# A change to a kernel

A Trainium2 kernel in raw Bass. Each change is traced through the code before it is run; then its result is given, and at the end why.

## The inputs

From the reference program:

~~~python
kernel_name = 'mk_metaformer_d2_conv_nhwc128_02ee6d'
~~~

The reference program's inputs, by name, type and shape:

~~~text
x: float32 [1, 256, 256, 128]
L0_conv_ln_scale: float32 [128]
L0_conv_ln_bias: float32 [128]
L0_conv_Wq: float32 [128, 128]
L0_conv_Wk: float32 [128, 128]
L0_conv_Wv: float32 [128, 128]
L0_conv_Wb: float32 [128, 4]
L0_conv_Wg: float32 [128, 128]
L0_conv_Wo: float32 [128, 128]
L0_ffn_W: float32 [128, 128]
L0_ffn_V: float32 [128, 128]
L0_ffn_gamma: float32 [128]
L0_ffn_beta: float32 [128]
L1_conv_ln_w: float32 [128]
L1_conv_ln_b: float32 [128]
L1_conv_W1: float32 [256, 256]
L1_conv_b1: float32 [256]
L1_conv_W2: float32 [64, 64]
L1_conv_b2: float32 [64]
L1_conv_W3: float32 [4, 4]
L1_conv_b3: float32 [4]
L1_conv_We: float32 [128, 128]
L1_conv_be: float32 [128]
L1_ffn_router_w: float32 [128, 8]
L1_ffn_router_b: float32 [8]
L1_ffn_expert_w: float32 [8, 128, 128]
L1_ffn_expert_b: float32 [8, 128]
~~~

## The kernel

This version passes the check below. Parts that the changes do not touch are left out, as marked.

~~~python
from contextlib import ExitStack
import numpy as np
import concourse.bass as bass
from concourse import mybir
F32 = mybir.dt.float32
F32R = mybir.dt.float32r
I32 = mybir.dt.int32
ACT = mybir.ActivationFunctionType
ALU = mybir.AluOpType
AX = mybir.AxisListType
P = 128
ROWS = 256
COLS = 256
TOK = ROWS * COLS
NT = COLS // P
HEADS, DH = 4, 32
EXPERTS = 8
EPS_LN, EPS_LNC, EPS_BN = 1e-5, 1e-6, 1e-5
TWICE_MUL, TWICE_ADD = 1.0 + EPS_LN, EPS_LN * EPS_LNC
SEG = 64
WARM = 16
LANES = TOK // SEG
G = 2
BATCH = G * P
NB = LANES // BATCH
STEPS = WARM + SEG
BLK = 16
NBLK = SEG // BLK
TOL = 2.0 ** -20
def need(engine, sem, rows, per=1):
    if isinstance(rows, int):
        if rows > 0:
            engine.wait_ge(sem, min(rows, ROWS) * per)
    else:
        engine.wait_ge(sem, rows * per if per > 1 else rows)
def settle(engine, passed):
    engine.sem_inc(passed, 1)
def inside(row, count=ROWS):
    return not isinstance(row, int) or 0 <= row < count
def pipeline(engine, body, first, last, loop_from, loop_to, unroll):
    for k in range(first, loop_from):
        body(k, k % unroll)
    with engine.Fori(0, (loop_to - loop_from) // unroll) as turn:
        for u in range(unroll):
            body(turn * unroll + (loop_from + u), (loop_from + u) % unroll)
    for k in range(loop_to, last):
        body(k, k % unroll)
QR = 4
QT = QR * NT
def norm_pass(nc, io, zt_d, bias_d):
    ctx = ExitStack()
    with ctx:
        def sb(name, shape, dt=F32):
            return ctx.enter_context(nc.sbuf_tensor(name, shape, dt))
        def sem(name):
            return ctx.enter_context(nc.semaphore(name))
        ident = sb("ident0", [P, P])
# ... lines 58 to 68 left out
        psT = [ctx.enter_context(nc.psum_tensor(f"psT0_{i}", [P, 2, 512], F32)) for i in range(2)]
        psB = [ctx.enter_context(nc.psum_tensor(f"psB0_{i}", [P, 512], F32)) for i in range(2)]
        w_in, setup, passed_pool, passed_dve = sem("w_in0"), sem("setup0"), sem("passed_pool0"), sem("passed_dve0")
# ... lines 72 to 81 left out
        def upto(engine, s, n, per=1):
            need(engine, s, min(n, N0) if isinstance(n, int) else n, per)
        block = ctx.enter_context(nc.Block())
        @block.sync
        def _(sp):
            for dst, src in ((ident[:], io["ident"]), (wb[:], io["WbPad"]), (ln_cols[:], io["ln_cols"])):
                sp.dma_start(dst, src).then_inc(w_in, 16)
            def body(m, u):
                if inside(m + 3, N0):
                    upto(sp, xh_s, m)
                    sp.dma_start(x_t[(u + 3) % 4][:], x_v[m + 3]).then_inc(x_in[(u + 3) % 4], 16)
                if inside(m, N0):
                    upto(sp, zt_s, m + 1)
                    sp.dma_start(zt_v[m], zt[u % 2][:]).then_inc(zt_out[u % 2], 16)
                    upto(sp, b_s, m + 1)
                    for r in range(QR):
                        sp.dma_start(b_v[m, r], bias[u % 2][DH * r:DH * r + HEADS, :]).then_inc(b_out[u % 2], 16)
            pipeline(sp, body, FIRST - 1, LAST, LOOP0, LOOP1, U)
            for u in range(2):
                sp.wait_ge(zt_out[u], 16 * N0 // 2)
                sp.wait_ge(b_out[u], 16 * QR * N0 // 2)
        @block.gpsimd
        def _(pool):
            pool.memset(mhalf[:], -0.5).then_inc(setup, 1)
            pool.wait_ge(setup, 1)
            def body(m, u):
                b = u % 2
                if inside(m + 2, N0):
                    upto(pool, mv_s, m + 3)
                    upto(pool, rs_s, m + 2)
                    settle(pool, passed_pool)
                    pool.tensor_scalar(v[:], mv[b][:, :, 1], TWICE_MUL, TWICE_ADD, ALU.mult, ALU.add).then_inc(v_s, 1)
                    upto(pool, v_s, m + 3)
                    upto(pool, xh_s, m + 1)
                    pool.tensor_tensor(rs[b][:], v[:], mhalf[:], ALU.pow).then_inc(rs_s, 1)
            pipeline(pool, body, FIRST, LAST, LOOP0, LOOP1, U)
        @block.vector
        def _(dve):
            def body(m, u):
                b, q = u % 2, (u + 2) % 4
                if inside(m + 2, N0):
                    dve.wait_ge(x_in[q], (m + 2 - q) * 4 + 16)
                    upto(dve, mv_s, m + 2)
                    for t in range(QT):
                        last = dve.bn_stats(stat[:, t, :], x_t[q][:, t, :])
                    last.then_inc(stat_s, 1)
                if inside(m, N0):
                    upto(dve, b_mm, m + 1)
                    upto(dve, b_out[b], m - b, 16 * QR // 2)
                    dve.tensor_scalar(bias[b][:], psB[b][:, 0:COLS], -1.0, None, ALU.mult).then_inc(b_s, 1)
                if inside(m + 2, N0):
                    upto(dve, stat_s, m + 3)
                    upto(dve, v_s, m + 1)
                    upto(dve, xh_s, m + 1)
                    settle(dve, passed_dve)
                    for t in range(QT):
                        last = dve.bn_aggr(mv[b][:, t, :], stat[:, t, :])
                    last.then_inc(mv_s, 1)
                    upto(dve, rs_s, m + 3)
                    upto(dve, mv_s, m + 3)
                    upto(dve, tr_mm, m + 1)
                    for t in range(QT):
                        last = dve.tensor_scalar(xh[b][:, t, :], x_t[q][:, t, :], mv[b][:, t, 0:1], rs[b][:, t:t + 1],
                                                 ALU.subtract, ALU.mult)
                    last.then_inc(xh_s, 1)
            pipeline(dve, body, FIRST, LAST, LOOP0, LOOP1, U)
        @block.scalar
        def _(act):
            act.wait_ge(w_in, 48)
            def body(m, u):
                a = (u + 1) % 2
                if inside(m + 1, N0):
                    upto(act, tr_mm, m + 2)
                    upto(act, zt_out[a], m + 1 - a, 8)
                    upto(act, b_mm, m)
                    for i in range(2):
                        last = act.activation(zt[a][:, i * 512:(i + 1) * 512], psT[a][:, i, :], ACT.Identity,
                                              bias=ln_cols[:, 1:2], scale=ln_cols[:, 0:1])
                    last.then_inc(zt_s, 1)
            pipeline(act, body, FIRST, LAST, LOOP0, LOOP1, U)
        @block.tensor
        def _(pe):
            pe.wait_ge(w_in, 48)
            def body(m, u):
                a = (u + 1) % 2
                if inside(m + 1, N0):
                    upto(pe, xh_s, m + 2)
                    upto(pe, zt_s, m)
                    for t in range(QT):
                        last = pe.transpose(psT[a][:, t // 4, (t % 4) * P:(t % 4 + 1) * P], xh[a][:, t, :], ident[:])
                    last.then_inc(tr_mm, 1)
                if inside(m, N0):
                    upto(pe, zt_s, m + 1)
                    upto(pe, b_s, m - 1)
                    for r in range(QR):
                        last = pe.matmul(psB[u % 2][DH * r:DH * (r + 1), 0:COLS], wb[:],
                                         zt[u % 2][:, r * COLS:(r + 1) * COLS], start=True, stop=True)
                    last.then_inc(b_mm, 1)
            pipeline(pe, body, FIRST, LAST, LOOP0, LOOP1, U)
def attention_pass(nc, io, zt_d, bias_d, t1_d, wx_d, bn_sb):
    ctx = ExitStack()
    with ctx:
        def sb(name, shape, dt=F32):
            return ctx.enter_context(nc.sbuf_tensor(name, shape, dt))
        def ps(name, shape):
            return ctx.enter_context(nc.psum_tensor(name, shape, F32))
        def sem(name):
            return ctx.enter_context(nc.semaphore(name))
        w_s = sb("w_s", [P, 4, P])
        wo_s = sb("wo_s", [P, P])
        wt_s = sb("wt_s", [P, P])
        ident = sb("ident", [P, P])
        half = sb("half", [P, DH])
        mhalf = sb("mhalf", [P, NT])
# ... lines 196 to 222 left out
        psT = [ps(f"psT{i}", [P, 512]) for i in range(2)]
# ... lines 224 to 226 left out
        w_in, setup_d, pad_out, passed_pool, passed_dve = (
            sem(n) for n in ("w_in", "setup_d", "pad_out", "passed_pool", "passed_dve"))
# ... lines 229 to 244 left out
        UNITS = 4
        block = ctx.enter_context(nc.Block())
        @block.sync
        def _(sp):
            loads = [(w_s[:, i, :], io[n]) for i, n in enumerate(("Wq", "Wk", "Wv", "Wg"))]
            loads += [(wo_s[:], io["Wo"]), (wt_s[:], io["WT"]), (ident[:], io["ident"])]
            loads += [(bias[:, t], bias_d[t * P:(t + 1) * P]) for t in range(NT)]
            for dst, src in loads:
                sp.dma_start(dst, src).then_inc(w_in, 16)
            sp.wait_ge(setup_d, 3)
            sp.dma_start(wx_d[:, 0:WARM], pad[:]).then_inc(pad_out, 16)
            def body(k, u):
                if inside(k + 3):
                    need(sp, vg_mm, k)
                    sp.dma_start(zT[(u + 3) % 4][:], z_v[k + 3]).then_inc(z_in[(u + 3) % 4], 16)
                if inside(k + 1):
                    need(sp, t1_s, k - 2)
                    sp.dma_start(x_t[(u + 1) % 4][:], x_v[k + 1]).then_inc(x_in[(u + 1) % 4], 16)
                if inside(k - 3):
                    need(sp, wx_s, k - 2)
                    sp.dma_start(wx_v[k - 3], wx[(u - 3) % 2][:]).then_inc(wx_out[(u - 3) % 2], 16)
                if inside(k - 2):
                    need(sp, t1_s, k - 1)
                    sp.dma_start(t1_v[k - 2], t1[u % 2][:]).then_inc(t1_out[u % 2], 16)
            pipeline(sp, body, FIRST - 2, LAST, LOOP0, LOOP1, U)
            sp.wait_ge(pad_out, 16)
            for u in range(2):
                sp.wait_ge(t1_out[u], 16 * ROWS // 2)
                sp.wait_ge(wx_out[u], 16 * ROWS // 2)
        @block.gpsimd
        def _(pool):
            pool.memset(mhalf[:], -0.5).then_inc(setup_d, 1)
            pool.memset(half[:], 0.5).then_inc(setup_d, 1)
            pool.memset(pad[:], 0.0).then_inc(setup_d, 1)
            pool.wait_ge(setup_d, 3)
            def body(k, u):
                a, b = (u + 1) % 2, u % 2
                if inside(k - 1):
                    need(pool, rtotal_s, k)
                    need(pool, rt_mm, k - 2)
                    pool.tensor_tensor(
                        spread[a][:].rearrange("p t (h d) -> p (t h) d", h=HEADS),
                        rtotal[a][:].unsqueeze(2).to_broadcast([P, NT * HEADS, DH]),
                        half[:].unsqueeze(1).to_broadcast([P, NT * HEADS, DH]), ALU.mult).then_inc(spread_s, 1)
                if inside(k - 2):
                    need(pool, mv2_s, k - 1)
                    need(pool, rs2_s, k - 3)
                    settle(pool, passed_pool)
                    pool.tensor_scalar(v2[b][:], mv2[b][:, :, 1], 1.0, EPS_LN, ALU.mult, ALU.add).then_inc(v2_s, 1)
                    need(pool, v2_s, k - 1)
                    need(pool, yh_s, k - 3)
                    pool.tensor_tensor(rs2[b][:], v2[b][:], mhalf[:], ALU.pow).then_inc(rs2_s, 1)
            pipeline(pool, body, FIRST, LAST, LOOP0, LOOP1, U)
        @block.vector
        def _(dve):
            dve.wait_ge(w_in, 9 * 16)
            def body(k, u):
# ... lines 302 to 354 left out
                if inside(k - 1):
# ... lines 356 to 361 left out
                    need(dve, out_mm, k - 2)
                    dve.tensor_tensor(og[a][:], gated[a][:], psO[:, COLS:2 * COLS], ALU.mult).then_inc(og_s, 1)
            pipeline(dve, body, FIRST, LAST, LOOP0, LOOP1, U)
            dve.wait_ge(wstat_s, ROWS)
            dve.bn_aggr(bn_sb[:, 0:2], wx_stat[:].rearrange("p r s -> p (r s)")).then_inc(wstat_s, 1)
        @block.scalar
        def _(act):
            def body(k, u):
                a, b = (u + 1) % 2, u % 2
                if inside(k):
                    for n in range(UNITS):
                        act.wait_ge(score_s, k * UNITS + n + 1)
                        need(act, tr_mm, k - 1, UNITS)
                        need(act, rtotal_s, k - 1)
                        for t in range(NT):
                            last = act.activation(prob[b][:, t, n, :], score[b][:, t, n, :], ACT.Exp,
                                                  bias=least[b][:, t, n:n + 1], scale=-1.0,
                                                  accum_out=total[b][:, t * HEADS + n:t * HEADS + n + 1])
                        last.then_inc(prob_s, 1)
                if inside(k + 1):
                    need(act, qk_mm, k + 2)
                    need(act, s_mm, k, UNITS)
                    act.activation(qT[a][:], psQK[:, 0:COLS], ACT.Identity, scale=-(DH ** -0.5))
                    act.activation(kT[a][:], psQK[:, COLS:2 * COLS], ACT.Identity).then_inc(qk_s, 1)
                if inside(k):
                    need(act, vg_mm, k + 1)
                    need(act, pv_mm, k - 1)
                    need(act, gated_s, k - 1)
                    act.activation(vv[b][:].rearrange("p t c -> p (t c)"), psVG[:, 0:COLS], ACT.Identity)
                    act.activation(th[b][:], psVG[:, COLS:2 * COLS], ACT.Tanh, scale=0.5).then_inc(vg_s, 1)
                if inside(k - 2):
                    need(act, yT_mm, k - 1)
                    need(act, wx_mm, k - 3)
                    act.activation(yT[b][:], psM[:, 0:COLS], ACT.Identity).then_inc(yT_s, 1)
                    need(act, wx_mm, k - 1)
                    need(act, wstat_s, k - 3)
                    need(act, wx_out[b], k - 2 - b, 8)
                    act.activation(wx[b][:], psM[:, COLS:2 * COLS], ACT.Identity).then_inc(wx_s, 1)
            pipeline(act, body, FIRST, LAST, LOOP0, LOOP1, U)
        @block.tensor
        def _(pe):
            pe.wait_ge(w_in, 9 * 16)
            def body(k, u):
# ... lines 405 to 433 left out
                if inside(k + 1):
# ... lines 435 to 437 left out
                    pe.matmul(psQK[:, 0:COLS], w_s[:, 0, :], zT[q][:], start=True, stop=True)
                    pe.matmul(psQK[:, COLS:2 * COLS], w_s[:, 1, :], zT[q][:], start=True, stop=True).then_inc(qk_mm, 1)
                if inside(k):
                    need(pe, vg_s, k)
                    for j in range(NT):
                        pe.matmul(psVG[:, j * P:(j + 1) * P], zT[u % 4][:, j * P:(j + 1) * P], w_s[:, 2, :],
                                  start=True, stop=True)
                    pe.matmul(psVG[:, COLS:2 * COLS], w_s[:, 3, :], zT[u % 4][:], start=True, stop=True).then_inc(vg_mm, 1)
                if inside(k - 1):
                    need(pe, probT_s, k, UNITS)
# ... lines 448 to 462 left out
                        last = pe.transpose(psO[:, COLS + t * P:COLS + (t + 1) * P], spread[a][:, t, :], ident[:])
                    last.then_inc(rt_mm, 1)
                if inside(k - 2):
                    need(pe, yT_s, k - 1)
                    pe.matmul(psM[:, COLS:2 * COLS], wt_s[:], yT[b][:], start=True, stop=True).then_inc(wx_mm, 1)
            pipeline(pe, body, FIRST, LAST, LOOP0, LOOP1, U)
def recurrence_pass(nc, io, t1_d, wx_d, t2_d, bn_sb):
    ctx = ExitStack()
    with ctx:
        def sb(name, shape, dt=F32):
            return ctx.enter_context(nc.sbuf_tensor(name, shape, dt))
        def ps(name, shape):
            return ctx.enter_context(nc.psum_tensor(name, shape, F32))
        def sem(name):
            return ctx.enter_context(nc.semaphore(name))
        vt_s = sb("vt_s", [P, P])
        ident = sb("ident_r", [P, P])
# ... lines 480 to 486 left out
        wxb = [sb(f"wxb{i}", [P, WARM + BATCH * SEG]) for i in range(2)]
        y = [sb(f"y{g}", [P, BLK, P]) for g in range(G)]
        pre = [sb(f"pre{g}", [P, 2, P]) for g in range(G)]
        t1b = [[sb(f"t1b{g}{i}", [P, BLK, P]) for i in range(2)] for g in range(G)]
        warm_mask = sb("warm_mask", [P, LANES])
        end_mask = sb("end_mask", [P, 1])
        starts = sb("starts", [P, LANES])
        ends = sb("ends", [P, 1 + LANES])
        guess = [sb(f"guess{g}", [P, P]) for g in range(G)]
        off = sb("off", [P, LANES])
        off2 = sb("off2", [P, LANES])
        off_max = sb("off_max", [P, 1])
        off_bad = sb("off_bad", [P, 1])
        ones = sb("ones_r", [P, 1])
        again = sb("again", [1, 1], I32)
        psY = [ps(f"psY{g}", [P, 512]) for g in range(G)]
        psT = [[ps(f"psT{g}{i}", [P, 4, P]) for i in range(2)] for g in range(G)]
        psF = ps("psF", [P, 512])
        c_in, c_ready, bn_c, bn_p = sem("c_in"), sem("c_ready"), sem("bn_c"), sem("bn_p")
        wx_in = [sem(f"wx_in{i}") for i in range(2)]
        wx_free = sem("wx_free")
        mm = [sem(f"mm{g}") for g in range(G)]
        pre_s = [sem(f"pre_s{g}") for g in range(G)]
        y_s = [sem(f"y_s{g}") for g in range(G)]
        guess_s = [sem(f"guess_s{g}") for g in range(G)]
        start_s = [sem(f"start_s{g}") for g in range(G)]
        begin_s = [sem(f"begin_s{g}") for g in range(G)]
        end_s = sem("end_s")
        tr = [sem(f"tr{g}") for g in range(G)]
        t2_s = [sem(f"t2_s{g}") for g in range(G)]
        t1_in = [[sem(f"t1_in{g}{i}") for i in range(2)] for g in range(G)]
        t2_out = [[sem(f"t2_out{g}{i}") for i in range(2)] for g in range(G)]
        off_s, bad_s, sum_mm, again_s, seen = sem("off_s"), sem("bad_s"), sem("sum_mm"), sem("again_s"), sem("seen")
        passed_r = {e: sem("passed_" + e + "2") for e in ("sp", "act", "pe", "dve")}
        CREDIT_OUT, CREDIT_T2 = 16, 2
        t1_v = t1_d.rearrange("(b g p k s) c -> b g k p s c", g=G, p=P, k=NBLK, s=BLK)
        t2_v = t2_d.rearrange("(b g p k s) c -> b g k p s c", g=G, p=P, k=NBLK, s=BLK)
        block = ctx.enter_context(nc.Block())
        def passes(engine, one_pass, passed):
            with engine.register("n_pass") as n_pass, engine.register("go_on") as go_on:
                engine.reg_mov(n_pass, 0)
                engine.reg_mov(go_on, 1)
                with engine.While(lambda: go_on):
                    n = engine.snap(n_pass)
                    one_pass(n)
                    engine.wait_ge(again_s, n + 1)
                    settle(engine, passed)
                    engine.reg_load(go_on, again[0:1, 0:1])
                    engine.drain().then_inc(seen, 1)
                    engine.reg_add(n_pass, n_pass, 1)
        @block.sync
        def _(sp):
            for dst, src in ((vt_s[:], io["VT"]), (ident[:], io["ident"]), (gb[:], io["bn_cols"])):
                sp.dma_start(dst, src).then_inc(c_in, 16)
            for g in range(G):
                for i in range(2):
                    sp.nop().then_inc(t2_out[g][i], CREDIT_OUT)
            def one_pass(n):
                def load_t1(b, k, g):
                    sp.wait_ge(t2_out[g][k % 2], (n * NB + b) * (8 * NBLK) + (k // 2) * 16 + CREDIT_OUT)
                    sp.dma_start(t1b[g][k % 2][:], t1_v[b, g, k]).then_inc(t1_in[g][k % 2], 16)
                with sp.Fori(0, NB // 2) as pair:
                    for i in range(2):
                        b = pair * 2 + i
                        sp.wait_ge(wx_free, n * NB + b + 1)
                        sp.dma_start(wxb[i][:], wx_d[:, bass.ds(b * (BATCH * SEG), WARM + BATCH * SEG)]
                                     ).then_inc(wx_in[i], 16)
                        for k in range(2):
                            for g in range(G):
                                load_t1(b, k, g)
                        for k in range(NBLK):
                            for g in range(G):
                                sp.wait_ge(t2_s[g], ((n * NB + b) * NBLK + (k + 1)) * 4 + CREDIT_T2)
                                sp.dma_start(t2_v[b, g, k], t1b[g][k % 2][:]).then_inc(t2_out[g][k % 2], 16)
                            if k + 2 < NBLK:
                                for g in range(G):
                                    load_t1(b, k + 2, g)
                for g in range(G):
                    for i in range(2):
                        sp.wait_ge(t2_out[g][i], (n + 1) * (NB * NBLK * 8) + CREDIT_OUT)
            passes(sp, one_pass, passed_r["sp"])
        @block.gpsimd
        def _(pool):
            pool.memset(mhalf[:], -0.5).then_inc(bn_p, 1)
            pool.tensor_scalar(var_e[:], bn_sb[:, 1:2], 1.0, EPS_BN, ALU.mult, ALU.add).then_inc(bn_p, 1)
            pool.wait_ge(bn_p, 2)
            pool.tensor_tensor(rstd[:], var_e[:], mhalf[:], ALU.pow).then_inc(bn_p, 1)
        @block.vector
        def _(dve):
            dve.nop().then_inc(wx_free, 2)
            for g in range(G):
                dve.nop().then_inc(t2_s[g], CREDIT_T2)
            dve.memset(ones[:], 1.0)
            dve.memset(warm_mask[:], 1.0).then_inc(bn_c, 1)
            dve.memset(end_mask[:], 0.0)
            dve.memset(ends[:], 0.0).then_inc(bn_c, 1)
# ... lines 583 to 588 left out
            dve.wait_ge(bn_p, 3)
            dve.tensor_tensor(bn_a[:], gb[:, 0:1], rstd[:], ALU.mult).then_inc(bn_c, 1)
            dve.wait_ge(bn_c, 4)
            dve.tensor_tensor(am[:], bn_a[:], bn_sb[:, 0:1], ALU.mult).then_inc(bn_c, 1)
            dve.wait_ge(bn_c, 5)
            dve.tensor_tensor(bn_b[:], gb[:, 1:2], am[:], ALU.subtract).then_inc(c_ready, 1)
            dve.wait_ge(c_ready, 1)
            def one_pass(n):
                with dve.Fori(0, NB // 2) as pair:
                    for i in range(2):
# ... lines 599 to 601 left out
                        wv = wxb[i][:]
                        dve.wait_ge(wx_in[i], n * (NB // 2 * 16) + pair * 16 + 16)
                        def step(s, j, g, now):
                            dve.wait_ge(mm[g], base + now + 1)
                            dve.scalar_tensor_tensor(
                                pre[g][:, j % 2, :],
                                wv[:, bass.ds(s + g * P * SEG, P, SEG)] if not isinstance(s, int)
                                else wv[:, s + g * P * SEG:s + g * P * SEG + (P - 1) * SEG + 1:SEG],
                                bn_a[:, 0:1], psY[g][:, 0:P], ALU.mult, ALU.add).then_inc(pre_s[g], 1)
                        for j in range(WARM):
                            for g in range(G):
                                step(j, j, g, j)
                        for g in range(G):
                            lanes = bass.ds(b * BATCH + g * P, P)
                            dve.wait_ge(y_s[g], base + WARM)
                            dve.tensor_tensor(guess[g][:], y[g][:, BLK - 1, :], warm_mask[:, lanes],
                                              ALU.mult).then_inc(guess_s[g], 1)
                        for g in range(G):
                            lanes = bass.ds(b * BATCH + g * P, P)
                            dve.wait_ge(guess_s[g], nb + 1)
                            dve.scalar_tensor_tensor(starts[:, lanes], ends[:, lanes], end_mask[:, 0:1], guess[g][:],
                                                     ALU.mult, ALU.add).then_inc(start_s[g], 1)
                        for g in range(G):
                            lanes = bass.ds(b * BATCH + g * P, P)
                            dve.wait_ge(start_s[g], nb + 1)
                            dve.tensor_scalar(y[g][:, BLK - 1, :], starts[:, lanes], 1.0, None,
                                              ALU.mult).then_inc(begin_s[g], 1)
                        with dve.Fori(0, NBLK // 2) as k2:
                            for ki in range(2):
                                k = k2 * 2 + ki
                                for g in range(G):
                                    dve.wait_ge(t1_in[g][ki], nb * (8 * NBLK) + k2 * 16 + 16)
                                for j in range(BLK):
                                    for g in range(G):
                                        step(k * BLK + (WARM + j), j, g, k * BLK + (WARM + j))
                                    if j % 4 == 1 and j > 4:
                                        add_states(nb, k, ki, (j - 5) // 4)
                                add_states(nb, k, ki, 3)
                        for g in range(G):
                            dve.wait_ge(y_s[g], base + STEPS)
                            last = dve.tensor_scalar(ends[:, bass.ds(b * BATCH + g * P + 1, P)], y[g][:, BLK - 1, :], 1.0,
                                                     None, ALU.mult)
                        last.then_inc(wx_free, 1)
                dve.wait_ge(wx_free, (n + 1) * NB + 2)
                dve.tensor_tensor(off[:], starts[:], ends[:, 0:LANES], ALU.subtract).then_inc(off_s, 1)
                dve.wait_ge(off_s, n * 3 + 1)
                dve.tensor_tensor(off2[:], off[:], off[:], ALU.mult).then_inc(off_s, 1)
                dve.wait_ge(off_s, n * 3 + 2)
                dve.tensor_reduce(off_max[:], off2[:], AX.X, ALU.max).then_inc(off_s, 1)
                dve.wait_ge(off_s, n * 3 + 3)
                dve.tensor_scalar(off_bad[:], off_max[:], TOL * TOL, None, ALU.is_gt).then_inc(bad_s, 1)
                dve.memset(warm_mask[:], 0.0)
                dve.memset(end_mask[:], 1.0)
                dve.wait_ge(sum_mm, n + 1)
                dve.tensor_copy(again[0:1, 0:1], psF[0:1, 0:1]).then_inc(again_s, 1)
                dve.wait_ge(seen, n * 4 + 3)
            def add_states(nb, k, ki, quad):
                for g in range(G):
                    dve.wait_ge(tr[g], (nb * NBLK + k) * 4 + quad + 1)
                    part = t1b[g][ki][:, 4 * quad:4 * quad + 4, :]
                    dve.tensor_tensor(part, psT[g][quad % 2][:], part, ALU.add).then_inc(t2_s[g], 1)
            passes(dve, one_pass, passed_r["dve"])
        @block.scalar
        def _(act):
            act.wait_ge(c_ready, 1)
            def one_pass(n):
                with act.Fori(0, NB) as b:
                    base = (n * NB + b) * STEPS
                    with act.Fori(0, STEPS, BLK) as s0:
                        for j in range(BLK):
                            for g in range(G):
                                act.wait_ge(pre_s[g], base + s0 + (j + 1))
                                act.activation(y[g][:, j, :], pre[g][:, j % 2, :], ACT.Sigmoid,
                                               bias=bn_b[:, 0:1]).then_inc(y_s[g], 1)
            passes(act, one_pass, passed_r["act"])
        @block.tensor
        def _(pe):
            pe.wait_ge(c_in, 48)
            pe.wait_ge(bn_c, 3)
            def one_pass(n):
                with pe.Fori(0, NB) as b:
                    nb = n * NB + b
                    base = nb * STEPS
                    def step(j, g):
                        pe.matmul(psY[g][:, 0:P], vt_s[:], y[g][:, (j - 1) % BLK, :], start=True,
                                  stop=True).then_inc(mm[g], 1)
                    def transposes(k, quad):
                        for g in range(G):
                            pe.wait_ge(t2_s[g], (nb * NBLK + k) * 4 + quad + 1)
                            for q in range(4):
                                last = pe.transpose(psT[g][quad % 2][:, q, :], y[g][:, 4 * quad + q, :], ident[:])
                            last.then_inc(tr[g], 1)
                    pe.wait_ge(wx_free, nb + 2)
                    for j in range(WARM):
                        for g in range(G):
                            if j:
                                pe.wait_ge(y_s[g], base + j)
                            step(j, g)
                    with pe.Fori(0, NBLK) as k:
                        for j in range(BLK):
                            for g in range(G):
                                if j == 0:
                                    pe.wait_ge(begin_s[g], nb + 1)
                                pe.wait_ge(y_s[g], base + k * BLK + (WARM + j))
                                step(j, g)
                            if j % 4 == 0 and j:
                                transposes(k, j // 4 - 1)
                        for g in range(G):
                            pe.wait_ge(y_s[g], base + k * BLK + (WARM + BLK))
                        transposes(k, 3)
                pe.wait_ge(bad_s, n + 1)
                pe.matmul(psF[0:1, 0:1], off_bad[:], ones[:], start=True, stop=True).then_inc(sum_mm, 1)
            passes(pe, one_pass, passed_r["pe"])
HALVES = 2
WID = 4
TILES = HALVES * WID
NM = ROWS // WID
FOLDED = 4
ROUTE, GAP = 15, 8
SUMS = 3
FX = 16
def mixer_pass(nc, io, t2_d, out_d):
    ctx = ExitStack()
    with ctx:
        def sb(name, shape, dt=F32):
            return ctx.enter_context(nc.sbuf_tensor(name, shape, dt))
        def ps(name, shape):
            return ctx.enter_context(nc.psum_tensor(name, shape, F32))
        def sem(name):
            return ctx.enter_context(nc.semaphore(name))
        ident = sb("ident_m", [P, P])
        ln_w, ln_b, be = sb("ln_w", [P, P]), sb("ln_b", [P, P]), sb("be", [P, P])
# ... lines 734 to 786 left out
        gateTl = [sb(f"gateTl{u}", [TILES * EXPERTS, P], F32R) for u in range(2)]
        acc = [sb(f"acc{u}", [P, TILES, P]) for u in range(2)]
        scaled = [sb(f"scaled{h}", [P, TILES // 2, EXPERTS // 2, P]) for h in range(HALVES)]
        psC = ps("psC", [P, 2, 512])
        psD = ps("psD", [P, 2, 512])
        psE = [ps(f"psE{i}", [P, 2, 512]) for i in range(2)]
        w_in, fold, fold_v = sem("w_in3"), sem("fold3"), sem("fold_v3")
        t2_in = [sem(f"t2_in{u}") for u in range(4)]
        statc_s, mvc_s, nmc_s, vc_s, rsc_s, bsc_s, t2e_s, xc_s, xw_s, xb_s, ug_s = (
            sem(n) for n in ("statc_s", "mvc_s", "nmc_s", "vc_s", "rsc_s", "bsc_s", "t2e_s", "xc_s", "xw_s", "xb_s",
                             "ug_s"))
        mix_mm, mT_s, we_mm, t3_s = sem("mix_mm"), sem("mT_s"), sem("we_mm"), sem("t3_s")
        state_s, mve_s, nme_s, ve_s, rse_s, bse_s, xe_s, xeT_mm, xh_s, xl_s = (
            sem(n) for n in ("state_s", "mve_s", "nme_s", "ve_s", "rse_s", "bse_s", "xe_s", "xeT_mm", "xh_sm", "xl_s"))
        route_mm, logit_s, route_s, th_s, gateT_mm, gateTh_s, eb_mm, acc_s = (
            sem(n) for n in ("route_mm", "logit_s", "route_s", "th_s", "gateT_mm", "gateTh_s", "eb_mm", "acc_s"))
        gateTl_s = sem("gateTl_s")
        ex_mm, ex_s, scaled_s, sum_s = sem("ex_mm"), sem("ex_s"), sem("scaled_s"), sem("sum_s")
        out_s = [sem(f"out_s{u}") for u in range(2)]
        passed_pool, passed_dve, passed_pe = sem("passed_pool3"), sem("passed_dve3"), sem("passed_pe3")
        def view(d):
            return d.rearrange("(h g n v) c -> h g n v c", h=HALVES, g=8, v=FX)
        t2_v, out_v = view(t2_d), view(out_d)
        FIRST, LAST, LOOP0, LOOP1, U = -3, NM, 4, 60, 4
        PAIRS = TILES // 2
        flat = "p t c -> p (t c)"
        def place(v, m, q, h):
            n = m * 4 - q * 4
            s = slice(n, n + FX) if isinstance(n, int) else bass.ds(n, FX)
            return v[h, :, s, q * WID:(q + 1) * WID, :]
        def upto(engine, s, n, per=1):
            need(engine, s, min(n, NM) if isinstance(n, int) else n, per)
        block = ctx.enter_context(nc.Block())
        @block.sync
        def _(sp):
            loads = [(ident[:], io["ident"]), (ln_w[:], io["ln_w"]), (ln_b[:], io["ln_b"]), (be[:], io["be"]),
                     (w1[:], io["W1"].rearrange("(t p) g -> p t g", t=2)),
                     (w2[:], io["W2e"].rearrange("(t p) g -> p t g", t=2)),
                     (w3t[:], io["W3eT"].rearrange("(t p) g -> p t g", t=2)),
                     (b12[:], io["b12"]), (b3[:], io["b3"]), (wet[:], io["WeT"]), (rw[:], io["rw"]),
                     (rb[:], io["rb"]), (dec[:], io["dec"]), (ew[:], io["ew"]), (eb[:], io["eb"])]
            for dst, src in loads:
                sp.dma_start(dst, src).then_inc(w_in, 16)
            def body(m, u):
                if inside(m + 4, NM):
                    upto(sp, xc_s, m + 1)
                    upto(sp, t2e_s, m + 1)
                    for h in range(HALVES):
                        sp.dma_start(t2[u][:, h * WID:(h + 1) * WID, :], place(t2_v, m + 4, u, h)
                                     ).then_inc(t2_in[u], 16)
                if inside(m - 1, NM):
                    q = (u - 1) % 4
                    for h in range(HALVES):
                        sp.wait_ge(sum_s, (m - 1) * 2 * SUMS + (h + 1) * SUMS)
                        sp.dma_start(place(out_v, m - 1, q, h), acc[q % 2][:, h * WID:(h + 1) * WID, :]
                                     ).then_inc(out_s[q % 2], 16)
            pipeline(sp, body, FIRST - 1, LAST + 1, LOOP0, LOOP1, U)
            for u in range(2):
                sp.wait_ge(out_s[u], 32 * NM // 2)
        @block.gpsimd
        def _(pool):
            pool.wait_ge(fold_v, FOLDED)
            def factors(n, mv, mv_s, mul, add, nm, nm_s, v, v_s, rs, rs_s, bs, bs_s, used_s):
                upto(pool, mv_s, n + 1)
                upto(pool, bs_s, n)
                pool.tensor_tensor(nm[:], mv[:, :, 0], minus[:], ALU.mult).then_inc(nm_s, 1)
                upto(pool, rs_s, n)
                settle(pool, passed_pool)
                pool.tensor_scalar(v[:], mv[:, :, 1], mul, add, ALU.mult, ALU.add).then_inc(v_s, 1)
                upto(pool, v_s, n + 1)
                upto(pool, used_s, n - 1)
                pool.tensor_tensor(rs[:], v[:], mhalf[:], ALU.pow).then_inc(rs_s, 1)
                upto(pool, rs_s, n + 1)
                upto(pool, nm_s, n + 1)
                pool.tensor_tensor(bs[:], nm[:], rs[:], ALU.mult).then_inc(bs_s, 1)
            def sum_half(n, v, h):
                x, hs, before = scaled[h], slice(h * WID, (h + 1) * WID), n * 2 * SUMS + h * SUMS
                pool.wait_ge(scaled_s, n * TILES + (h + 1) * TILES // 2)
                pool.tensor_tensor(x[:, :, 0:2, :], x[:, :, 0:2, :], x[:, :, 2:4, :], ALU.add).then_inc(sum_s, 1)
                pool.wait_ge(sum_s, before + 1)
                pool.tensor_tensor(x[:, :, 0, :], x[:, :, 0, :], x[:, :, 1, :], ALU.add).then_inc(sum_s, 1)
                pool.wait_ge(sum_s, before + 2)
                pool.wait_ge(ex_s, n * 4 * TILES + (h + 1) * 2 * TILES)
                pool.tensor_tensor(acc[v][:, hs, :], acc[v][:, hs, :], x[:, :, 0, :], ALU.add).then_inc(sum_s, 1)
            def body(m, u):
                a, b = (u + 1) % 2, u % 2
                if inside(m + 2, NM):
                    upto(pool, xw_s, m + 3)
                    upto(pool, ug_s, m + 2)
                    pool.tensor_tensor(xb[:], xw[:], ln_b[:].unsqueeze(1).to_broadcast([P, TILES, P]),
                                       ALU.add).then_inc(xb_s, 1)
                if inside(m - 1, NM):
                    sum_half(m - 1, a, 1)
                if inside(m + 3, NM):
                    q = (u + 3) % 4
                    pool.wait_ge(t2_in[q], (m + 3 - q) * 8 + 32)
                    upto(pool, t3_s, m + 2)
                    for h in range(HALVES):
                        hs = slice(h * WID, (h + 1) * WID)
                        last = pool.tensor_tensor(t2e[a][:, hs, :], t2[q][:, hs, :],
                                                  out_b[:, h, :].unsqueeze(1).to_broadcast([P, WID, P]), ALU.add)
                    last.then_inc(t2e_s, 1)
                if inside(m + 3, NM):
                    factors(m + 3, mvc, mvc_s, TWICE_MUL, TWICE_ADD, nmc, nmc_s, vc, vc_s, rsc[a], rsc_s, bsc[a],
                            bsc_s, xc_s)
                if inside(m, NM):
                    sum_half(m, b, 0)
                if inside(m + 2, NM):
                    factors(m + 2, mve, mve_s, 1.0, EPS_LN, nme, nme_s, ve, ve_s, rse[b], rse_s, bse[b], bse_s, xe_s)
            pipeline(pool, body, FIRST, LAST + 1, LOOP0, LOOP1, U)
# ... lines 897 to 958 left out
                def route_next():
                    for n in steps:
                        route(m + 1, a, n)
                        break
# ... lines 963 to 1045 left out
            def scale_pair(m, b, p):
                for i in range(2):
                    t = 2 * p + i
                    act.wait_ge(ex_mm, (m * PAIRS + p) * 4 + 2 + i + 1)
                    if t == 0:
                        upto(act, route_s, m + 1, ROUTE)
                    if t % WID == 0 and not (isinstance(m, int) and m == 0):
                        act.wait_ge(sum_s, (m - 1) * 2 * SUMS + (t // WID + 1) * SUMS)
                    for e in range(4):
                        last = act.activation(scaled[t // WID][:, t % WID, e, :], psE[i][:, 1, e * P:(e + 1) * P],
                                              ACT.Identity, scale=gate[b][:, t, 4 + e:5 + e])
                    last.then_inc(scaled_s, 1)
# ... lines 1058 to 1131 left out
            def split3(out, x_h, x_l, w_h, w_l):
                pe.matmul(out, x_h, w_h, start=True, stop=False)
                pe.matmul(out, x_h, w_l, start=False, stop=False)
                return pe.matmul(out, x_l, w_h, start=False, stop=True)
            def transpose_gates(m, a):
                upto(pe, route_s, m + 2, ROUTE)
                upto(pe, t3_s, m + 3)
                settle(pe, passed_pe)
                pe.transpose(psD[0:TILES * EXPERTS, 0, 0:P], gate[a][:].rearrange("p t e -> p (t e)"),
                             ident[:]).then_inc(gateT_mm, 1)
# ... lines 1142 to 1196 left out
def metaformer(nc, io, out_d):
    zt_d = nc.dram_tensor("zt_scratch", [P, TOK], F32, kind="Internal").ap()
    bias_d = nc.dram_tensor("bias_scratch", [ROWS, HEADS, COLS], F32, kind="Internal").ap()
    t1_d = nc.dram_tensor("t1_scratch", [TOK, P], F32, kind="Internal").ap()
    t2_d = nc.dram_tensor("t2_scratch", [TOK, P], F32, kind="Internal").ap()
    wx_d = nc.dram_tensor("wx_scratch", [P, WARM + TOK], F32, kind="Internal").ap()
    with nc.sbuf_tensor("bn_sb", [P, 2], F32) as bn_sb:
        norm_pass(nc, io, zt_d, bias_d)
        attention_pass(nc, io, zt_d, bias_d, t1_d, wx_d, bn_sb)
        recurrence_pass(nc, io, t1_d, wx_d, t2_d, bn_sb)
        mixer_pass(nc, io, t2_d, out_d)
# ... lines 1208 to 1243 left out
def kernel(**inputs):
    import concourse.bacc as bacc
    from concourse.bass_utils import run_bass_kernel_spmd
    arrays = layouts({n: np.asarray(v) for n, v in inputs.items()})
    nc = bacc.Bacc("TRN2", target_bir_lowering=False, num_devices=1)
    io = {n: nc.dram_tensor("in_" + n, v.shape, F32, kind="ExternalInput").ap() for n, v in arrays.items()}
    out = nc.dram_tensor("out", (TOK, P), F32, kind="ExternalOutput").ap()
    metaformer(nc, io, out)
    r = run_bass_kernel_spmd(nc, [{"in_" + n: v for n, v in arrays.items()}], core_ids=[0])
    return r.results[0]["out"].reshape(1, ROWS, COLS, P)
~~~

## The check

Each version is built for the chip and then run in the instruction-level simulator with its race detector on. The run must end, and the outputs must be finite and agree with the reference within bounds. A version can fail by a data race, a semaphore race, a deadlock, NaN or inf, wrong values, a read of memory that it has not written, or a refusal by the build. The simulator fills memory that was never written with NaN and refuses most reads of bytes that still belong to an earlier tile.

## Change 1, to the kernel above

~~~diff
--- before.py
+++ after.py
@@ -17,15 +17,16 @@
 EXPERTS = 8
 EPS_LN, EPS_LNC, EPS_BN = 1e-5, 1e-6, 1e-5
 TWICE_MUL, TWICE_ADD = 1.0 + EPS_LN, EPS_LN * EPS_LNC
-SEG = 64
+SEG = 32
 WARM = 16
 LANES = TOK // SEG
-G = 2
+G = 4
 BATCH = G * P
 NB = LANES // BATCH
 STEPS = WARM + SEG
-BLK = 16
+BLK = 8
 NBLK = SEG // BLK
+QUADS = BLK // 4
 TOL = 2.0 ** -20
 def need(engine, sem, rows, per=1):
     if isinstance(rows, int):
@@ -185,8 +186,10 @@
             return ctx.enter_context(nc.sbuf_tensor(name, shape, dt))
         def ps(name, shape):
             return ctx.enter_context(nc.psum_tensor(name, shape, F32))
+        sems = []
         def sem(name):
-            return ctx.enter_context(nc.semaphore(name))
+            sems.append(nc.alloc_semaphore(name))
+            return sems[-1]
         w_s = sb("w_s", [P, 4, P])
         wo_s = sb("wo_s", [P, P])
         wt_s = sb("wt_s", [P, P])
@@ -466,6 +469,9 @@
                     need(pe, yT_s, k - 1)
                     pe.matmul(psM[:, COLS:2 * COLS], wt_s[:], yT[b][:], start=True, stop=True).then_inc(wx_mm, 1)
             pipeline(pe, body, FIRST, LAST, LOOP0, LOOP1, U)
+    nc.all_engine_barrier()
+    nc.clear_and_free_semaphores(sems)
+    nc.all_engine_barrier()
 def recurrence_pass(nc, io, t1_d, wx_d, t2_d, bn_sb):
     ctx = ExitStack()
     with ctx:
@@ -493,15 +499,13 @@
         starts = sb("starts", [P, LANES])
         ends = sb("ends", [P, 1 + LANES])
         guess = [sb(f"guess{g}", [P, P]) for g in range(G)]
-        off = sb("off", [P, LANES])
-        off2 = sb("off2", [P, LANES])
+        off = warm_mask
         off_max = sb("off_max", [P, 1])
         off_bad = sb("off_bad", [P, 1])
         ones = sb("ones_r", [P, 1])
         again = sb("again", [1, 1], I32)
         psY = [ps(f"psY{g}", [P, 512]) for g in range(G)]
-        psT = [[ps(f"psT{g}{i}", [P, 4, P]) for i in range(2)] for g in range(G)]
-        psF = ps("psF", [P, 512])
+        psT = [ps(f"psTr{g}", [P, 4, P]) for g in range(G)]
         c_in, c_ready, bn_c, bn_p = sem("c_in"), sem("c_ready"), sem("bn_c"), sem("bn_p")
         wx_in = [sem(f"wx_in{i}") for i in range(2)]
         wx_free = sem("wx_free")
@@ -511,14 +515,13 @@
         guess_s = [sem(f"guess_s{g}") for g in range(G)]
         start_s = [sem(f"start_s{g}") for g in range(G)]
         begin_s = [sem(f"begin_s{g}") for g in range(G)]
-        end_s = sem("end_s")
         tr = [sem(f"tr{g}") for g in range(G)]
         t2_s = [sem(f"t2_s{g}") for g in range(G)]
         t1_in = [[sem(f"t1_in{g}{i}") for i in range(2)] for g in range(G)]
         t2_out = [[sem(f"t2_out{g}{i}") for i in range(2)] for g in range(G)]
         off_s, bad_s, sum_mm, again_s, seen = sem("off_s"), sem("bad_s"), sem("sum_mm"), sem("again_s"), sem("seen")
         passed_r = {e: sem("passed_" + e + "2") for e in ("sp", "act", "pe", "dve")}
-        CREDIT_OUT, CREDIT_T2 = 16, 2
+        CREDIT_OUT, CREDIT_T2 = 16, 1
         t1_v = t1_d.rearrange("(b g p k s) c -> b g k p s c", g=G, p=P, k=NBLK, s=BLK)
         t2_v = t2_d.rearrange("(b g p k s) c -> b g k p s c", g=G, p=P, k=NBLK, s=BLK)
         block = ctx.enter_context(nc.Block())
@@ -545,22 +548,24 @@
                 def load_t1(b, k, g):
                     sp.wait_ge(t2_out[g][k % 2], (n * NB + b) * (8 * NBLK) + (k // 2) * 16 + CREDIT_OUT)
                     sp.dma_start(t1b[g][k % 2][:], t1_v[b, g, k]).then_inc(t1_in[g][k % 2], 16)
-                with sp.Fori(0, NB // 2) as pair:
-                    for i in range(2):
-                        b = pair * 2 + i
-                        sp.wait_ge(wx_free, n * NB + b + 1)
-                        sp.dma_start(wxb[i][:], wx_d[:, bass.ds(b * (BATCH * SEG), WARM + BATCH * SEG)]
-                                     ).then_inc(wx_in[i], 16)
-                        for k in range(2):
+                def load_wx(b):
+                    sp.wait_ge(wx_free, n * NB + b + 1)
+                    sp.dma_start(wxb[b % 2][:], wx_d[:, b * (BATCH * SEG):(b + 1) * (BATCH * SEG) + WARM]
+                                 ).then_inc(wx_in[b % 2], 16)
+                load_wx(0)
+                for b in range(NB):
+                    for k in range(2):
+                        for g in range(G):
+                            load_t1(b, k, g)
+                    if b + 1 < NB:
+                        load_wx(b + 1)
+                    for k in range(NBLK):
+                        for g in range(G):
+                            sp.wait_ge(t2_s[g], ((n * NB + b) * NBLK + (k + 1)) * QUADS + CREDIT_T2)
+                            sp.dma_start(t2_v[b, g, k], t1b[g][k % 2][:]).then_inc(t2_out[g][k % 2], 16)
+                        if k + 2 < NBLK:
                             for g in range(G):
-                                load_t1(b, k, g)
-                        for k in range(NBLK):
-                            for g in range(G):
-                                sp.wait_ge(t2_s[g], ((n * NB + b) * NBLK + (k + 1)) * 4 + CREDIT_T2)
-                                sp.dma_start(t2_v[b, g, k], t1b[g][k % 2][:]).then_inc(t2_out[g][k % 2], 16)
-                            if k + 2 < NBLK:
-                                for g in range(G):
-                                    load_t1(b, k + 2, g)
+                                load_t1(b, k + 2, g)
                 for g in range(G):
                     for i in range(2):
                         sp.wait_ge(t2_out[g][i], (n + 1) * (NB * NBLK * 8) + CREDIT_OUT)
@@ -626,17 +631,16 @@
                             dve.wait_ge(start_s[g], nb + 1)
                             dve.tensor_scalar(y[g][:, BLK - 1, :], starts[:, lanes], 1.0, None,
                                               ALU.mult).then_inc(begin_s[g], 1)
-                        with dve.Fori(0, NBLK // 2) as k2:
-                            for ki in range(2):
-                                k = k2 * 2 + ki
+                        for j in range(SEG):
+                            if j % BLK == 0:
                                 for g in range(G):
-                                    dve.wait_ge(t1_in[g][ki], nb * (8 * NBLK) + k2 * 16 + 16)
-                                for j in range(BLK):
-                                    for g in range(G):
-                                        step(k * BLK + (WARM + j), j, g, k * BLK + (WARM + j))
-                                    if j % 4 == 1 and j > 4:
-                                        add_states(nb, k, ki, (j - 5) // 4)
-                                add_states(nb, k, ki, 3)
+                                    dve.wait_ge(t1_in[g][j // BLK % 2], nb * (8 * NBLK) + (j // BLK // 2 * 16 + 16))
+                            for g in range(G):
+                                step(WARM + j, j, g, WARM + j)
+                                if j % 4 == 1 and j > 4:
+                                    add_states(nb, j // 4 - 1, g)
+                        for g in range(G):
+                            add_states(nb, SEG // 4 - 1, g)
                         for g in range(G):
                             dve.wait_ge(y_s[g], base + STEPS)
                             last = dve.tensor_scalar(ends[:, bass.ds(b * BATCH + g * P + 1, P)], y[g][:, BLK - 1, :], 1.0,
@@ -645,21 +649,20 @@
                 dve.wait_ge(wx_free, (n + 1) * NB + 2)
                 dve.tensor_tensor(off[:], starts[:], ends[:, 0:LANES], ALU.subtract).then_inc(off_s, 1)
                 dve.wait_ge(off_s, n * 3 + 1)
-                dve.tensor_tensor(off2[:], off[:], off[:], ALU.mult).then_inc(off_s, 1)
+                dve.tensor_tensor(off[:], off[:], off[:], ALU.mult).then_inc(off_s, 1)
                 dve.wait_ge(off_s, n * 3 + 2)
-                dve.tensor_reduce(off_max[:], off2[:], AX.X, ALU.max).then_inc(off_s, 1)
+                dve.tensor_reduce(off_max[:], off[:], AX.X, ALU.max).then_inc(off_s, 1)
                 dve.wait_ge(off_s, n * 3 + 3)
                 dve.tensor_scalar(off_bad[:], off_max[:], TOL * TOL, None, ALU.is_gt).then_inc(bad_s, 1)
                 dve.memset(warm_mask[:], 0.0)
                 dve.memset(end_mask[:], 1.0)
                 dve.wait_ge(sum_mm, n + 1)
-                dve.tensor_copy(again[0:1, 0:1], psF[0:1, 0:1]).then_inc(again_s, 1)
+                dve.tensor_copy(again[0:1, 0:1], psY[0][0:1, 0:1]).then_inc(again_s, 1)
                 dve.wait_ge(seen, n * 4 + 3)
-            def add_states(nb, k, ki, quad):
-                for g in range(G):
-                    dve.wait_ge(tr[g], (nb * NBLK + k) * 4 + quad + 1)
-                    part = t1b[g][ki][:, 4 * quad:4 * quad + 4, :]
-                    dve.tensor_tensor(part, psT[g][quad % 2][:], part, ALU.add).then_inc(t2_s[g], 1)
+            def add_states(nb, quad, g):
+                dve.wait_ge(tr[g], nb * (SEG // 4) + (quad + 1))
+                part = t1b[g][quad // QUADS % 2][:, 4 * (quad % QUADS):4 * (quad % QUADS) + 4, :]
+                dve.tensor_tensor(part, psT[g][:], part, ALU.add).then_inc(t2_s[g], 1)
             passes(dve, one_pass, passed_r["dve"])
         @block.scalar
         def _(act):
@@ -685,32 +688,30 @@
                     def step(j, g):
                         pe.matmul(psY[g][:, 0:P], vt_s[:], y[g][:, (j - 1) % BLK, :], start=True,
                                   stop=True).then_inc(mm[g], 1)
-                    def transposes(k, quad):
-                        for g in range(G):
-                            pe.wait_ge(t2_s[g], (nb * NBLK + k) * 4 + quad + 1)
-                            for q in range(4):
-                                last = pe.transpose(psT[g][quad % 2][:, q, :], y[g][:, 4 * quad + q, :], ident[:])
-                            last.then_inc(tr[g], 1)
+                    def transposes(quad, g):
+                        pe.wait_ge(t2_s[g], nb * (SEG // 4) + (quad + CREDIT_T2))
+                        for q in range(4):
+                            last = pe.transpose(psT[g][:, q, :], y[g][:, 4 * (quad % QUADS) + q, :], ident[:])
+                        last.then_inc(tr[g], 1)
                     pe.wait_ge(wx_free, nb + 2)
                     for j in range(WARM):
                         for g in range(G):
                             if j:
                                 pe.wait_ge(y_s[g], base + j)
                             step(j, g)
-                    with pe.Fori(0, NBLK) as k:
-                        for j in range(BLK):
-                            for g in range(G):
-                                if j == 0:
-                                    pe.wait_ge(begin_s[g], nb + 1)
-                                pe.wait_ge(y_s[g], base + k * BLK + (WARM + j))
-                                step(j, g)
+                    for j in range(SEG):
+                        for g in range(G):
+                            if j == 0:
+                                pe.wait_ge(begin_s[g], nb + 1)
+                            pe.wait_ge(y_s[g], base + (WARM + j))
+                            step(j, g)
                             if j % 4 == 0 and j:
-                                transposes(k, j // 4 - 1)
-                        for g in range(G):
-                            pe.wait_ge(y_s[g], base + k * BLK + (WARM + BLK))
-                        transposes(k, 3)
+                                transposes(j // 4 - 1, g)
+                    for g in range(G):
+                        pe.wait_ge(y_s[g], base + STEPS)
+                        transposes(SEG // 4 - 1, g)
                 pe.wait_ge(bad_s, n + 1)
-                pe.matmul(psF[0:1, 0:1], off_bad[:], ones[:], start=True, stop=True).then_inc(sum_mm, 1)
+                pe.matmul(psY[0][0:1, 0:1], off_bad[:], ones[:], start=True, stop=True).then_inc(sum_mm, 1)
             passes(pe, one_pass, passed_r["pe"])
 HALVES = 2
 WID = 4
@@ -790,6 +791,7 @@
         psC = ps("psC", [P, 2, 512])
         psD = ps("psD", [P, 2, 512])
         psE = [ps(f"psE{i}", [P, 2, 512]) for i in range(2)]
+        passed_pool, passed_dve, passed_pe = sem("passed_pool3"), sem("passed_dve3"), sem("passed_pe3")
         w_in, fold, fold_v = sem("w_in3"), sem("fold3"), sem("fold_v3")
         t2_in = [sem(f"t2_in{u}") for u in range(4)]
         statc_s, mvc_s, nmc_s, vc_s, rsc_s, bsc_s, t2e_s, xc_s, xw_s, xb_s, ug_s = (
@@ -803,7 +805,6 @@
         gateTl_s = sem("gateTl_s")
         ex_mm, ex_s, scaled_s, sum_s = sem("ex_mm"), sem("ex_s"), sem("scaled_s"), sem("sum_s")
         out_s = [sem(f"out_s{u}") for u in range(2)]
-        passed_pool, passed_dve, passed_pe = sem("passed_pool3"), sem("passed_dve3"), sem("passed_pe3")
         def view(d):
             return d.rearrange("(h g n v) c -> h g n v c", h=HALVES, g=8, v=FX)
         t2_v, out_v = view(t2_d), view(out_d)
~~~

### Trace

1. The hunks, in order.
   - Constants: SEG 32, G 4, BLK 8, QUADS 2. Derived: LANES 2048, BATCH 512, NB 4, STEPS 48, NBLK 4.
   - attention_pass: semaphores come from `alloc_semaphore`, then barrier, clear-and-free, barrier.
   - recurrence buffers: `off` becomes `warm_mask`, `off2` goes, `psT` becomes one bank per g, `psF` goes, `end_s` goes, CREDIT_T2 is 1.
   - SP: batch loop unrolled, `load_wx(b + 1)` issued early.
   - DVE: block loop unrolled, `add_states` per g.
   - Last sum goes through `psY[0]`.
   - PE: `transposes` per g, unrolled.
   - mixer: the `passed_*` semaphores are created earlier.

2. PSUM. `psY` is 4 × [P, 512] F32, one 2 KiB bank each. `psT` is 4 × [P, 4, P], 4·128·4 = 2048 bytes each. That is eight banks of eight, with `psF` gone. It fits exactly.

3. SBUF in bytes per partition.
   - `wxb`: 2 × (16 + 512·32)·4 = 131,200.
   - `y`: 4 × 4096 = 16,384. `pre`: 4 × 1024 = 4096. `t1b`: 8 × 4096 = 32,768.
   - `warm_mask`, `starts`, `ends`: 8192 + 8192 + 8196 = 24,580.
   - `guess`: 2048. `vt_s` and `ident`: 1024.
   - Sum: 212,100. The Trainium skill's SBUF page leaves about 208 KiB, some 212,800 bytes, so about 700 remain.
   - The visible columns and the names used (`gb`, `rstd`, `bn_a`, `am`, `bn_b`, `var_e`, `mhalf`, `bn_sb`) are about a dozen columns, some 60 bytes, or near 450 if each took 32 bytes. The declarations at lines 480 to 486 are left out. On this account there is room, narrowly.

4. `wxb` indexing. Does the largest strided read leave the tile? With s = 47, g = 3: 47 + 3·4096 + 127·32 = 16,399, the last of 16,400 columns. The sliced stop is 16,400. The last load, b = 3, ends at 4·16,384 + 16 = 65,552 = WARM + TOK. Both fit.

5. SP credits. `load_wx(b)` waits wx_free ≥ 4n + b + 1, with 2 seeded. b = 0 and 1 pass at once in pass 0. b = 2 needs 3, batch 0 finished, and it overwrites slot 0, batch 0's slot. Could SP block there while DVE needs SP? SP reaches that wait at loop b = 1, after batch 0's stores and after `load_t1(1, 0..1, g)`; batch 0's end needs nothing further from SP, and batch 1's wx is already issued. At b = 2 the wait for 4 needs batch 1, whose stores SP has passed. DVE waits wx_in 32n + 16·pair + 16; each slot gets two loads per pass, 32. Agreement.

6. t1 tiles. Each slot takes two loads per batch, 32 = 8·NBLK. DVE at j = 0, 8, 16, 24 waits slots 0, 1, 0, 1 for 16, 16, 32, 32 above 32·nb. The k = 2 load needs the k = 0 store, which waits t2_s ≥ (4nb + 1)·2 + 1 = 8nb + 3: credit 1 plus quads 0 and 1, added at j = 5 and j = 9. That precedes the j = 16 wait. The k = 3 store needs 8nb + 9, met after quad 7. The load reusing a slot waits `t2_out`, 32nb + 16(k//2) + 16, so the store has finished reading. The parts add up: quad 5 takes slot 5//2 % 2 = 0 and rows 4 to 7, which is k = 2.

7. The single `psT[g]`: can PE rewrite it while DVE reads, a bank collision? PE waits t2_s ≥ 8nb + quad + 1. Quad 0 of batch 0 takes the credit; quad 1 needs 2, posted by the add that reads quad 0. Quad 0 of batch 1 needs 9, all eight adds. DVE waits tr ≥ 8nb + quad + 1. Strict alternation closes it.

8. Is there a cycle? PE transposes quad 0 after `step(4, g)`; DVE adds it after `step(5, g)`. PE at j = 8 wants t2_s = 2, already supplied by DVE at j = 5. At j = 28 PE transposes quad 6 and DVE adds it at 29. Quad 7 waits y_s ≥ base + 48 and t2_s from quad 6. Each wait points backwards.

9. The `y` ring is now 8 deep. Act writes slot j % 8 at step j. Quad 0's slots 0 to 3 are transposed at j = 4, and rewritten from step 8. That rewrite needs `pre_s`, hence mm of step 8, a matmul issued after the transposes; the TensorE page states matmuls complete in program order, and a transpose is one. Quad 1, transposed after `step(8, g)`, is rewritten from step 12. Quad 7 is transposed last and slot 4 falls due at warm step 4 of the next batch, behind later matmuls. Slot 7 at the end of warm-up: WARM − 1 = 15 maps to slot 7, and y_s base + 16 precedes guess. WARM and STEPS are multiples of 8, so act's Fori makes six whole trips.

10. `pre` slots: j % 2 agrees between DVE and act, since WARM and BLK are even. Act reading `pre` step j − 2 finishes before y_s j − 1, which PE awaits for the matmul DVE needs. Ordered.

11. `off = warm_mask`. Who still needs the mask? `guess` is its only printed reader, closed by guess_s each batch. The difference is written after wx_free shows all batches done; square and maximum are separated by off_s 3n + 1, 2, 3; the zero memset comes after the maximum is complete. The next pass reads zeros, which is what the second pass wants, after the again_s wait, whose increment sits on a later DVE instruction. The overwritten ones are not needed again.

12. `psY[0]` as sum target. PE waits bad_s, posted after every DVE step read of psY. DVE copies after sum_mm. The next pass's matmul into that bank: its wx_free ≥ nb + 2 is already met (6 at nb = 4), so does it race the copy? PE first waits again_s ≥ n + 1, incremented by the copy itself. Closed. `start=True` overwrites old contents.

13. Initial contents. `y[g][:, 7]` is read by the first matmul. Lines 583 to 588, which may write it, are left out; the bn_c counts (2 before, 4 after bn_a) show one increment there. No verdict from that.

14. Semaphores. DMA completions in attention are consumed: SP waits pad_out, t1_out and wx_out; w_in is awaited at 9·16; the printed input credits are consumed per row. The final wstat_s increment and the unread `passed_*` counts lie before the barrier that precedes the clear, and a second barrier precedes reuse. The Trainium skill does not say how this builder's barrier treats completions. Recurrence now names 64 semaphores; the hardware has 256 and attention's are returned. The mixer move changes allocation order only.

15. Weighing. No printed line gives a fault. The riskiest access is PE rewriting single-buffered `psT[g]`, closed by `pe.wait_ge(t2_s[g], nb * (SEG // 4) + (quad + CREDIT_T2))`. Residual doubt rests on the narrow SBUF margin and the semaphore clear. The forecast is a pass.

Verdict before the run: it passes the check (chance of passing: 82 in 100).

### Result

The version passed the check.

## Why change 1 passed

A near version failed with a semaphore race:

~~~text
SemaphoreRace: SP (I-4428) increments semaphore 121:c_in from 0 to 16 but is not ordered after Pool (I-4424), which cleared it: on hardware the increment may land before that and be discarded.
~~~

From that version to this one:

~~~diff
--- before.py
+++ after.py
@@ -472,4 +472,5 @@
     nc.all_engine_barrier()
     nc.clear_and_free_semaphores(sems)
+    nc.all_engine_barrier()
 def recurrence_pass(nc, io, t1_d, wx_d, t2_d, bn_sb):
     ctx = ExitStack()
~~~

The easiest place to break is where attention's semaphores are handed on to recurrence. `sem` in `attention_pass` now calls `nc.alloc_semaphore(name)`, and after the block come a barrier, `nc.clear_and_free_semaphores(sems)` and a second `nc.all_engine_barrier()`. The first barrier puts the clear after attention's engine work. Only the second puts recurrence's increments after the clear.

The near version lacks exactly that second barrier. Its message says Pool (I-4424) cleared semaphore 121, now `c_in`, and SP (I-4428) raised it from 0 to 16 without being ordered after the clear. The amount and name fit SP's opening loads, `sp.dma_start(dst, src).then_inc(c_in, 16)`; which of the three it is, the message does not say (likely the first). SP has no wait before them, so it could run ahead while Pool was still clearing. A discarded increment would leave PE short at `pe.wait_ge(c_in, 48)`: that hang is not run.

The rule comes from the message: an increment of a reused semaphore must be ordered after its clear. That engines run independently and meet only through semaphores is the Trainium skill's, on its architecture page.

The single `psT[g]` is held by the `t2_s` and `tr` alternation, as traced.

On a chip. No chip run of this version is shown, and a pass in the simulator leaves that open.

The trace in hindsight. The forecast was right. Step 14 decided it: "a second barrier precedes reuse" names the line whose absence fails the near version, though it does not say that SP's first loads of `c_in` have no wait of their own. Recounted, the 212,100 bytes, the eight PSUM banks, the 64 semaphores and the `t2_s` values all come out the same.

Step 14's "input credits are consumed per row" rests on left-out lines, since the waits on `z_in` and `x_in` are not printed; step 3's margin and step 13 also rest on left-out lines. The result settles, for build and simulator, the SBUF space, the first contents of `y` and the semaphore clear. The final weighing ranks `psT[g]` first, where the near version shows the clear to be the sharper risk.

To carry over. Where a change clears and frees semaphores so that a later phase can reuse their numbers, check for a barrier after the clear as well as before it, and look at the later phase's first increment that no wait precedes, such as an opening DMA load.
